# Which skill weights get their scale norm from TensorE Gram matmuls and which from VectorE maxima, with the step schedule moved to match

A Trainium2 kernel in raw Bass, reviewed for correctness before it was run.

## The reference

~~~python
import numpy as np
import jax
import jax.numpy as jnp
def _softmax(x, axis=-1):
    return jax.nn.softmax(x, axis=axis)
def _gelu(x):
    return jax.nn.gelu(x, approximate=True)
def _silu(x):
    return jax.nn.silu(x)
def _sigmoid(x):
    return jax.nn.sigmoid(x)
def _layernorm(x, axis=-1, eps=1e-05):
    m = jnp.mean(x, axis=axis, keepdims=True)
    v = jnp.var(x, axis=axis, keepdims=True)
    return (x - m) / jnp.sqrt(v + eps)
def _scatter_add(tgt, idx, src, axis=0):
    return tgt.at[idx].add(src)
def _segment_sum(src, seg, n):
    return jax.ops.segment_sum(src, seg, n)
kernel_name = 'mk_cond_resid_d1_seqx_r8_198ce9'
def setup_inputs(seed: int=0):
    np.random.seed(seed)
    _w = jnp.asarray
    def _rec_inputs():
        import jax
        import jax.numpy as jnp
        _rk = jax.random.key(seed)
        x = 7.22e-05 + 1 * jax.random.normal(jax.random.fold_in(_rk, 1), (32, 128, 128), jnp.float32)
        _lenS = 128 - jax.random.randint(jax.random.fold_in(_rk, 7), (32,), 0, max(1, 128 // 4) + 1, jnp.int32)
        _lenS2 = 128 - jax.random.randint(jax.random.fold_in(_rk, 8), (32,), 0, max(1, 128 // 4) + 1, jnp.int32)
        cond_8 = -0.104238 + 1.01173 * jax.random.normal(jax.random.fold_in(_rk, 11), (32, 8), jnp.float32)
        return (x, cond_8)
    x, cond_8 = _rec_inputs()
    def _L0_cond_setup():
        import jax, jax.numpy as jnp
        import numpy as np
        TOP_K = 2
        NUM_MOE_LAYERS = 12
        def _gemma_mlp(x, gate_w, up_w, down_w):
            g = jnp.einsum('bsh,hi->bsi', x, gate_w)
            u = jnp.einsum('bsh,hi->bsi', x, up_w)
            return jnp.einsum('bsi,ih->bsh', jax.nn.gelu(g, approximate=True) * u, down_w)
        key = jax.random.key(seed)
        ks = jax.random.split(key, 8)
        B, S, H, I, E = (32, 32, 128, 512, 8)
        std = 0.02
        return {'x': jax.random.normal(ks[0], (B, S, H), jnp.float32), 'router_logits': jax.random.normal(ks[1], (B, E), jnp.float32), 'skill_gate': jax.random.normal(ks[2], (E, H, I), jnp.float32) * std, 'skill_up': jax.random.normal(ks[3], (E, H, I), jnp.float32) * std, 'skill_down': jax.random.normal(ks[4], (E, I, H), jnp.float32) * std, 'shared_gate': jax.random.normal(ks[5], (H, I), jnp.float32) * std, 'shared_up': jax.random.normal(ks[6], (H, I), jnp.float32) * std, 'shared_down': jax.random.normal(ks[7], (I, H), jnp.float32) * std}
    _L0_cond_all = _L0_cond_setup()
    _L0_cond_in = {k: v for k, v in _L0_cond_all.items() if k in ('skill_gate', 'skill_up', 'skill_down', 'shared_gate', 'shared_up', 'shared_down')}
    del _L0_cond_all
    return {'x': x, 'cond_8': cond_8, 'L0_cond_skill_gate': _L0_cond_in['skill_gate'], 'L0_cond_skill_up': _L0_cond_in['skill_up'], 'L0_cond_skill_down': _L0_cond_in['skill_down'], 'L0_cond_shared_gate': _L0_cond_in['shared_gate'], 'L0_cond_shared_up': _L0_cond_in['shared_up'], 'L0_cond_shared_down': _L0_cond_in['shared_down']}
def reference(x, cond_8, L0_cond_skill_gate, L0_cond_skill_up, L0_cond_skill_down, L0_cond_shared_gate, L0_cond_shared_up, L0_cond_shared_down):
    import jax
    import jax.numpy as jnp
    def _L0_cond_ref(x, router_logits, skill_gate, skill_up, skill_down, shared_gate, shared_up, shared_down):
        import jax, jax.numpy as jnp
        import numpy as np
        TOP_K = 2
        NUM_MOE_LAYERS = 12
        def _gemma_mlp(x, gate_w, up_w, down_w):
            g = jnp.einsum('bsh,hi->bsi', x, gate_w)
            u = jnp.einsum('bsh,hi->bsi', x, up_w)
            return jnp.einsum('bsi,ih->bsh', jax.nn.gelu(g, approximate=True) * u, down_w)
        B = x.shape[0]
        E = skill_gate.shape[0]
        rw = jax.nn.softmax(router_logits.astype(jnp.float32), axis=-1)
        w, sel = jax.lax.top_k(rw, TOP_K)
        w = w / w.sum(axis=-1, keepdims=True)
        w = w.astype(x.dtype)
        scale = 1.0 / NUM_MOE_LAYERS
        w = scale * w + (1.0 - scale) * jax.lax.stop_gradient(w)
        dense_w = jnp.zeros((B, E), x.dtype).at[jnp.arange(B)[:, None], sel].add(w)
        def step(acc, params):
            g, u, d, we = params
            return (acc + we[:, None, None] * _gemma_mlp(x, g, u, d), None)
        out, _ = jax.lax.scan(step, jnp.zeros_like(x), (skill_gate, skill_up, skill_down, dense_w.T))
        out = out + _gemma_mlp(x, shared_gate, shared_up, shared_down)
        return out
    x = x + _L0_cond_ref(x, cond_8, L0_cond_skill_gate, L0_cond_skill_up, L0_cond_skill_down, L0_cond_shared_gate, L0_cond_shared_up, L0_cond_shared_down)
    return x
_drawn_inputs = setup_inputs
def setup_inputs(seed=0):
    import zlib
    import numpy as np
    out = dict(_drawn_inputs(seed))
    spreads = {}
    factors = {'cond_8': 7.115,
     'L0_cond_skill_gate': 6.409,
     'L0_cond_skill_up': 6.323,
     'L0_cond_skill_down': 6.326,
     'L0_cond_shared_gate': 4.734,
     'L0_cond_shared_up': 4.652,
     'L0_cond_shared_down': 4.649}
    for name, (base, spread) in spreads.items():
        noise = np.random.default_rng([zlib.crc32(name.encode()), seed]).standard_normal(out[name].shape)
        drawn = base * np.exp(spread * noise) if base else spread * noise
        out[name] = jnp.asarray(drawn.astype(out[name].dtype))
    for name, factor in factors.items():
        out[name] = (out[name] * factor).astype(out[name].dtype)
    return out
~~~

## The kernel before

This version passed the check below.

~~~python
from contextlib import ExitStack
import concourse.bass as bass
from concourse import mybir
ALU = mybir.AluOpType
ACT = mybir.ActivationFunctionType
AX = mybir.AxisListType
F32 = mybir.dt.float32
F16 = mybir.dt.float16
BF16 = mybir.dt.bfloat16
I32 = mybir.dt.int32
U32 = mybir.dt.uint32
P = 128
TOP_K = 2
NUM_MOE_LAYERS = 12
EXP_MASK = 0x3F800000
SCALE_FIELD = 204
INV_FIELD = 254 - SCALE_FIELD
ONE_EXP = float(2 ** 23)
HIDDEN_SHIFT = float(2.0 ** -43)
NORM_FLOOR = float(2.0 ** -40)
ROW_FLOOR = NORM_FLOOR / P
def build(nc, xT, cond, skills, shared, outT):
    B, E = cond.shape
    H = xT.shape[0]
    S = xT.shape[1] // B
    W = shared.shape[1]
    I = W // 3
    C = I // P
    GR = 512 // S
    G = B // GR
    GN = GR * S
    assert H == P and S == P and I == GN and C == 4 and G == 8 and E == 8
    GATE, UP, DOWN = 0, 1, 2
    SH = G * C
    SK = B * TOP_K
    STEPS = SH + SK
    LAG = 6
    NH = LAG + 1
    N32 = 4
    XF, XA = 2, 5
    NG = 3
    ctx = ExitStack()
    with ctx:
        def sb(name, shape, dt):
            return ctx.enter_context(nc.sbuf_tensor(name, shape, dt))
        def ps(name, shape, dt=F32):
            return ctx.enter_context(nc.psum_tensor(name, shape, dt))
        def sem(name):
            return ctx.enter_context(nc.semaphore(name))
        xT32 = sb("xT32", [P, B * S], F32)
        x2 = sb("x2", [P, B, 2, S], F16)
        wsh32 = sb("wsh32", [P, W], F32)
        wsh = sb("wsh", [P, 3, 2, I], F16)
        wsk32 = sb("wsk32", [P, 3 * E * I], F32)
        wsk = sb("wsk", [P, 3 * 2 * E * I], F16)
        gel = sb("gel", [P, NG, GN], F32)
        h32 = sb("h32", [P, N32, GN], F32)
        h2 = sb("h2", [P, NH, C, 2, S], F16)
        zeros = sb("zeros", [P, GN], BF16)
        ones = sb("ones", [P, P], BF16)
        ident = sb("ident", [P, P], F32)
        parts = sb("parts", [P, E // 2], F32)
        floor = sb("floor", [P, 3 + XF], BF16)
        diag = sb("diag", [P, P], BF16)
        DC, GC, UC, XC, KC = 0, 1, 2, 3, 3 + G
        NS = 6 + G
        n_all = sb("n_all", [P, NS], F32)
        top = sb("top", [P, NS], F32)
        top2 = sb("top2", [P, NS], BF16)
        e_bits = sb("e_bits", [P, NS], U32)
        s_bits = sb("s_bits", [P, NS], I32)
        i_bits = sb("i_bits", [P, NS], I32)
        sc = s_bits[:, :].bitcast(F32)
        inv = i_bits[:, :].bitcast(F32)
        sh_gate = sb("sh_gate", [P, G], F32)
        sh_factor = sb("sh_factor", [P, G], F32)
        sh_inv = sb("sh_inv", [P, G], F32)
        sk_gate = sb("sk_gate", [P, G], F32)
        sk_factor = sb("sk_factor", [P, B, TOP_K], F32)
        sk_inv = sb("sk_inv", [P, G], F32)
        up_inv = sb("up_inv", [P, 1], F32)
        tmp_g = sb("tmp_g", [P, G], F32)
        tmp_k = sb("tmp_k", [P, 2, G], F32)
        logits = sb("logits", [B, E], F32)
        neg_max = sb("neg_max", [B, 1], F32)
        expv = sb("expv", [B, E], F32)
        expsum = sb("expsum", [B, 1], F32)
        rsum = sb("rsum", [B, 1], F32)
        probs = sb("probs", [B, E], F32)
        top_v = sb("top_v", [B, 8], F32)
        top_i = sb("top_i", [B, 8], U32)
        pair = sb("pair", [B, 1], F32)
        rpair = sb("rpair", [B, 1], F32)
        w_raw = sb("w_raw", [B, TOP_K], F32)
        w_live = sb("w_live", [B, TOP_K], F32)
        route = sb("route", [B, 2 * TOP_K], F32)
        warm = sb("warm", [B, 2], F32)
        ones32 = sb("ones32", [B, P], F32)
        spread = sb("spread", [B, B, 2 * TOP_K], F32)
        wexp = sb("wexp", [P, B, TOP_K], F32)
        PER_WORD = 2 * GR
        digit = sb("digit", [1, G, PER_WORD], F32)
        digits = sb("digits", [1, G, PER_WORD], F32)
        words_f = sb("words_f", [1, G], F32)
        words = sb("words", [1, G], I32)
        g_ps = [ps(f"g_ps{k}", [P, GN]) for k in range(2)]
        u_ps = [ps(f"u_ps{k}", [P, GN]) for k in range(2)]
        o_ps = [ps(f"o_ps{k}", [P, GN]) for k in range(2)]
        n_ps = [ps(f"n_ps{k}", [P, GN]) for k in range(2)]
        cond_in = sem("cond_in")
        x_in = [sem(f"x_in{n}") for n in range(4)]
        sh_in = [sem(f"sh_in{q}") for q in range(3)]
        sk_in = [sem(f"sk_in{q}") for q in range(3)]
        zeros_ok = sem("zeros_ok")
        zeroed = sem("zeroed")
        consts = sem("consts")
        r_negmax = sem("r_negmax")
        r_exp = sem("r_exp")
        r_step = sem("r_step")
        r_spread = sem("r_spread")
        r_routed = sem("r_routed")
        r_wexp = sem("r_wexp")
        r_words = sem("r_words")
        top_ok = sem("top_ok")
        part_ok = sem("part_ok")
        gram_ok = sem("gram_ok")
        diag_ok = sem("diag_ok")
        norm_ok = sem("norm_ok")
        n_red = sem("n_red")
        s_step = sem("s_step")
        scaled = sem("scaled")
        t_step = sem("t_step")
        tab_sh = sem("tab_sh")
        tab_sk = sem("tab_sk")
        x_hi_ok = sem("x_hi_ok")
        x_lo_ok = sem("x_lo_ok")
        sh_hi_ok = sem("sh_hi_ok")
        sh_lo_ok = sem("sh_lo_ok")
        sk_hi_ok = sem("sk_hi_ok")
        sk_lo_ok = sem("sk_lo_ok")
        g_ready = sem("g_ready")
        u_ready = sem("u_ready")
        gelu_ok = sem("gelu_ok")
        h_ok = sem("h_ok")
        hi_ok = sem("hi_ok")
        first_down = sem("first_down")
        lo_ok = sem("lo_ok")
        group_done = sem("group_done")
        row_done = sem("row_done")
        group_added = sem("group_added")
        row_added = sem("row_added")
        stored = sem("stored")
        FIRST, X_NEXT, K_GATE, X_REST, K_UP, K_DOWN = range(6)
        K_OF = (K_GATE, K_UP, K_DOWN)
        GRAMS = (K_GATE, K_UP)
        COLS = [(DC, XC + XF), (XC + XF, XC + XA), (KC, KC + 1), (XC + XA, XC + G), (KC + 1, KC + 2), (KC + 2, KC + 3)]
        def group(t):
            return t // C
        TOP_AT = {1: (2,), 3: (3, 4), 10: (5,), 11: (6,), 12: (7,)}
        TOP_OF = {FIRST: 3 + XF, X_NEXT: 3 + XA, X_REST: 3 + G, K_DOWN: 4 + G}
        PART_AT = {16: 0, 18: 1, 20: 2, 22: 3}
        K_STEPS = [5, 10]
        MASK_AT = {3: X_NEXT, 9: K_GATE, 12: X_REST, 14: K_UP, 23: K_DOWN}
        SPREAD_AT = {4: X_NEXT, 11: K_GATE, 14: X_REST, 16: K_UP, 26: K_DOWN}
        ROUTE_AT = 6
        ROUTED_AT = 11
        TABLE_AT = {4: X_NEXT, 15: X_REST}
        SKILL_TABLES_AT = 27
        X_AT = {3: 0, 5: 2, 8: 3, 11: 4, 15: 5, 19: 6, 23: 7}
        X_NTH = {1: 1} | {j: n + 2 for n, j in enumerate(X_AT.values())}
        EG = 2
        PIECES = {12 + 2 * n: n for n in range(3 * E // EG)}
        def lag(t):
            return 3 if t < 12 else 4 if t < 18 else 5 if t < 24 else LAG
        def down_of(t):
            return t - lag(t)
        def x_part(j, part):
            return x2[:, j * GR:(j + 1) * GR, part, :]
        def x_full(j):
            return xT32[:, j * GN:(j + 1) * GN].rearrange("p (r s) -> p r s", r=GR)
        def piece_of(n):
            kind, g = divmod(n, E // EG)
            w = EG * I
            a = (kind * E // EG + g) * w
            hi, lo = ((2 * kind + part) * E * I + g * w for part in range(2))
            return kind, wsk32[:, a:a + w], wsk[:, hi:hi + w], wsk[:, lo:lo + w]
        wsk_bytes = wsk[:, :].bitcast(mybir.dt.uint8)
        def high_bits(ap):
            return ap.bitcast(BF16).rearrange("p (n two) -> p n two", two=2)[:, :, 1]
        def hidden_hi(t):
            return h2[:, t % NH, :, 0, :]
        def hidden_lo(t):
            return h2[:, t % NH, :, 1, :]
        def hidden_full(t):
            return h32[:, t % N32, :].rearrange("p (c s) -> p c s", c=C)
        block = ctx.enter_context(nc.Block())
        @block.sync
        def _(sp):
            sp.dma_start(logits[:, :], cond).then_inc(cond_in, 16)
            for q in (GATE, UP, DOWN):
                sp.dma_start(wsh32[:, q * I:(q + 1) * I], shared[:, q * I:(q + 1) * I]).then_inc(sh_in[q], 16)
            for n, (a, b) in enumerate(((1, XF), (XF, XA), (XA, G))):
                sp.dma_start(xT32[:, a * GN:b * GN], xT[:, a * GN:b * GN]).then_inc(x_in[1 + n], 16)
            for q in (GATE, UP, DOWN):
                sp.dma_start(wsk32[:, q * E * I:(q + 1) * E * I], skills[:, q * E * I:(q + 1) * E * I]).then_inc(sk_in[q], 16)
            for j in range(G - 1):
                sp.wait_ge(row_added, GR * (j + 1))
                sp.dma_start(outT[:, j * GN:(j + 1) * GN], xT32[:, j * GN:(j + 1) * GN]).then_inc(stored, 16)
            for a, b in ((B - GR, B - 1), (B - 1, B)):
                sp.wait_ge(row_added, b)
                sp.dma_start(outT[:, a * S:b * S], xT32[:, a * S:b * S]).then_inc(stored, 16)
            sp.wait_ge(stored, 16 * (G + 1))
        @block.gpsimd
        def _(pool):
            nc.gpsimd.memset(zeros[:, :], 0.0).then_inc(zeros_ok, 1)
            nc.gpsimd.memset(ones32[:, :], 1.0).then_inc(consts, 1)
            nc.gpsimd.memset(ones[:, :], 1.0).then_inc(consts, 1)
            nc.gpsimd.memset(floor[:, :], ROW_FLOOR).then_inc(consts, 1)
            nc.gpsimd.memset(ident[:, :], 0.0).then_inc(zeroed, 1)
            pool.wait_ge(zeroed, 1)
            nc.gpsimd.affine_select(out=ident[:, :], in_=ident[:, :], compare_op=ALU.not_equal, fill=1.0, base=0,
                                    pattern=[[-1, P]], channel_multiplier=1).then_inc(consts, 1)
            for m in range(PER_WORD):
                last = nc.gpsimd.memset(digit[:, :, m], float(8 ** m))
            last.then_inc(consts, 1)
            def shared_tables(n):
                a, b = (0 if n == FIRST else COLS[n][0] - XC), COLS[n][1] - XC
                nth = (FIRST, X_NEXT, X_REST).index(n) + 1
                pool.wait_ge(scaled, n + 1)
                if n == FIRST:
                    nc.gpsimd.tensor_scalar(up_inv[:, :], inv[:, UC:UC + 1], 1.0 / HIDDEN_SHIFT, None, ALU.mult).then_inc(t_step, 1)
                nc.gpsimd.tensor_scalar(sh_factor[:, a:b], sc[:, XC + a:XC + b], HIDDEN_SHIFT, sc[:, GC:GC + 1], ALU.mult, ALU.mult)
                nc.gpsimd.tensor_scalar(sh_gate[:, a:b], inv[:, XC + a:XC + b], inv[:, GC:GC + 1], None, ALU.mult)
                pool.wait_ge(t_step, nth)
                nc.gpsimd.tensor_scalar(tmp_g[:, a:b], inv[:, XC + a:XC + b], up_inv[:, 0:1], inv[:, DC:DC + 1],
                                        ALU.mult, ALU.mult).then_inc(t_step, 1)
                pool.wait_ge(t_step, nth + 1)
                nc.gpsimd.tensor_tensor(sh_inv[:, a:b], tmp_g[:, a:b], sh_gate[:, a:b], ALU.mult).then_inc(tab_sh, 1)
            def skill_tables():
                ix, sx = inv[:, XC:XC + G], sc[:, XC:XC + G]
                pool.wait_ge(scaled, K_DOWN + 1)
                nc.gpsimd.tensor_scalar(tmp_k[:, 0, :], sx, HIDDEN_SHIFT, sc[:, KC:KC + 1], ALU.mult, ALU.mult)
                nc.gpsimd.tensor_scalar(tmp_k[:, 1, :], ix, inv[:, KC + 1:KC + 2], 1.0 / HIDDEN_SHIFT, ALU.mult, ALU.mult)
                nc.gpsimd.tensor_scalar(sk_gate[:, :], ix, inv[:, KC:KC + 1], inv[:, KC + 2:KC + 3], ALU.mult, ALU.mult).then_inc(t_step, 1)
                pool.wait_ge(t_step, 5)
                nc.gpsimd.tensor_tensor(sk_inv[:, :], tmp_k[:, 1, :], sk_gate[:, :], ALU.mult).then_inc(t_step, 1)
                pool.wait_ge(t_step, 6)
                nc.gpsimd.tensor_scalar(sk_gate[:, :], ix, inv[:, KC:KC + 1], None, ALU.mult)
                pool.wait_ge(r_wexp, 1)
                nc.gpsimd.tensor_tensor(sk_factor[:, :, :].rearrange("p (j r) k -> p j (r k)", r=GR),
                                        tmp_k[:, 0, :].unsqueeze(2).broadcast_to([P, G, GR * TOP_K]),
                                        wexp[:, :, :].rearrange("p (j r) k -> p j (r k)", r=GR), ALU.mult).then_inc(tab_sk, 1)
            shared_tables(FIRST)
            for t in range(C, STEPS):
                pool.wait_ge(hi_ok, t - C + 1)
                if t in X_AT:
                    pool.wait_ge(x_lo_ok, X_NTH[X_AT[t]])
                if t in PIECES:
                    pool.wait_ge(sk_lo_ok, PIECES[t] + 1)
                nc.gpsimd.tensor_tensor(hidden_lo(t), hidden_full(t), hidden_hi(t), ALU.subtract).then_inc(lo_ok, 1)
                if t in TABLE_AT:
                    shared_tables(TABLE_AT[t])
                if t == SKILL_TABLES_AT:
                    skill_tables()
        @block.scalar
        def _(act):
            act.dma_start(xT32[:, 0:GN], xT[:, 0:GN]).then_inc(x_in[0], 16)
            act.wait_ge(consts, 1)
            nc.scalar.activation(warm[:, 0:1], ones32[:, 0:1], ACT.Exp)
            act.wait_ge(r_negmax, 1)
            act.wait_ge(cond_in, 16)
            nc.scalar.activation(expv[:, :], logits[:, :], ACT.Exp, bias=neg_max[:, 0:1],
                                 accum_out=expsum[:, :]).then_inc(r_exp, 1)
            nc.scalar.activation(warm[:, 1:2], ones32[:, 0:1], ACT.Gelu_apprx_tanh)
            def shared_high(q):
                col = (GC, UC, DC)[q]
                nc.scalar.activation(wsh[:, q, 0, :], wsh32[:, q * I:(q + 1) * I], ACT.Copy,
                                     scale=sc[:, col:col + 1]).then_inc(sh_hi_ok, 1)
            def gelu(t):
                act.wait_ge(g_ready, t + 1)
                if t < C:
                    scale = 1.0
                elif t < SH:
                    scale = sh_gate[:, group(t):group(t) + 1]
                else:
                    scale = sk_gate[:, (t - SH) // 8:(t - SH) // 8 + 1]
                nc.scalar.activation(gel[:, t % NG, :], g_ps[t % 2][:, :], ACT.Gelu_apprx_tanh,
                                     scale=scale).then_inc(gelu_ok, 1)
            def cast(t):
                act.wait_ge(h_ok, t + 1)
                nc.scalar.copy(hidden_hi(t), hidden_full(t)).then_inc(hi_ok, 1)
            def x_high(j):
                act.wait_ge(scaled, (FIRST if j < XF else X_NEXT if j < XA else X_REST) + 1)
                nc.scalar.activation(x_part(j, 0), x_full(j), ACT.Copy, scale=sc[:, XC + j:XC + j + 1]).then_inc(x_hi_ok, 1)
            def skill_high(n):
                kind, w, hi, _ = piece_of(n)
                act.wait_ge(scaled, K_OF[kind] + 1)
                nc.scalar.activation(hi, w, ACT.Copy, scale=sc[:, KC + kind:KC + kind + 1]).then_inc(sk_hi_ok, 1)
            for t in range(STEPS):
                if t == C:
                    act.wait_ge(tab_sh, 1)
                if t == 2 * C:
                    act.wait_ge(tab_sh, 2)
                if t == XA * C:
                    act.wait_ge(tab_sh, 3)
                if t == SH:
                    act.wait_ge(tab_sk, 1)
                gelu(t)
                if t == 2:
                    act.wait_ge(scaled, FIRST + 1)
                    shared_high(GATE)
                    x_high(1)
                    shared_high(UP)
                if t == 3:
                    shared_high(DOWN)
                if t > C:
                    cast(t - 1)
                if t in X_AT:
                    x_high(X_AT[t])
                if t in PIECES:
                    skill_high(PIECES[t])
            cast(STEPS - 1)
        @block.vector
        def _(dve):
            def tops(col, src):
                nc.vector.tensor_reduce(top[:, col:col + 1], src, AX.X, ALU.max, apply_absolute_value=True).then_inc(top_ok, 1)
            def top_shared(q):
                dve.wait_ge(sh_in[q], 16)
                tops((GC, UC, DC)[q], wsh32[:, q * I:(q + 1) * I])
            def top_x(j):
                dve.wait_ge(x_in[0 if j == 0 else 1 if j < XF else 2 if j < XA else 3], 16)
                tops(XC + j, xT32[:, j * GN:(j + 1) * GN])
            def part_top(n):
                if n == 0:
                    dve.wait_ge(sk_in[DOWN], 16)
                nc.vector.tensor_reduce(parts[:, n:n + 1], wsk32[:, (2 * E + 2 * n) * I:(2 * E + 2 * n + 2) * I], AX.X, ALU.max,
                                        apply_absolute_value=True).then_inc(part_ok, 1)
            def mask(n):
                a, b = COLS[n]
                if n == K_DOWN:
                    dve.wait_ge(part_ok, E // 2)
                    tops(KC + DOWN, parts[:, :])
                if n not in GRAMS:
                    dve.wait_ge(top_ok, TOP_OF[n])
                    nc.vector.tensor_tensor(top2[:, a:b], top[:, a:b], top[:, a:b], ALU.mult).then_inc(diag_ok, 1)
                else:
                    kind = K_OF.index(n)
                    dve.wait_ge(gram_ok, kind + 1)
                    nc.vector.scalar_tensor_tensor(out=diag[:, :], in0=n_ps[0][:, 0:P], scalar=NORM_FLOOR,
                                                   in1=ident[:, :], op0=ALU.add, op1=ALU.mult).then_inc(diag_ok, 1)
            def scales(n):
                a, b = COLS[n]
                dve.wait_ge(norm_ok, n + 1)
                norm = n_ps[1][:, 0:b - a]
                if n in GRAMS:
                    norm = n_all[:, a:b]
                    nc.vector.tensor_reduce(norm, n_ps[1][:, 0:P], AX.X, ALU.max).then_inc(n_red, 1)
                    dve.wait_ge(n_red, K_OF.index(n) + 1)
                nc.vector.tensor_scalar(e_bits[:, a:b], norm.bitcast(U32), 1, EXP_MASK,
                                        ALU.logical_shift_right, ALU.bitwise_and).then_inc(s_step, 1)
                dve.wait_ge(s_step, n + 1)
                nc.vector.tensor_scalar(i_bits[:, a:b], e_bits[:, a:b], 1.0, INV_FIELD * ONE_EXP, ALU.mult, ALU.add)
                nc.vector.tensor_scalar(s_bits[:, a:b], e_bits[:, a:b], -1.0, SCALE_FIELD * ONE_EXP,
                                        ALU.mult, ALU.add).then_inc(scaled, 1)
                dve.wait_ge(scaled, n + 1)
            def x_low(j):
                dve.wait_ge(x_hi_ok, X_NTH[j])
                nc.vector.scalar_tensor_tensor(out=x_part(j, 1), in0=x_full(j), scalar=sc[:, XC + j:XC + j + 1],
                                               in1=x_part(j, 0), op0=ALU.mult, op1=ALU.subtract).then_inc(x_lo_ok, 1)
            def skill_low(n):
                kind, w, hi, lo = piece_of(n)
                dve.wait_ge(sk_hi_ok, n + 1)
                nc.vector.scalar_tensor_tensor(out=lo, in0=w, scalar=sc[:, KC + kind:KC + kind + 1], in1=hi,
                                               op0=ALU.mult, op1=ALU.subtract).then_inc(sk_lo_ok, 1)
            def shared_low(q, n):
                col = (GC, UC, DC)[q]
                dve.wait_ge(sh_hi_ok, n)
                nc.vector.scalar_tensor_tensor(out=wsh[:, q, 1, :], in0=wsh32[:, q * I:(q + 1) * I],
                                               scalar=sc[:, col:col + 1], in1=wsh[:, q, 0, :],
                                               op0=ALU.mult, op1=ALU.subtract).then_inc(sh_lo_ok, 1)
            def hidden(t):
                if t == C:
                    dve.wait_ge(tab_sh, 1)
                if t == XF * C:
                    dve.wait_ge(tab_sh, 2)
                if t == XA * C:
                    dve.wait_ge(tab_sh, 3)
                if t == SH:
                    dve.wait_ge(tab_sk, 1)
                dve.wait_ge(gelu_ok, t + 1)
                dve.wait_ge(u_ready, t + 1)
                if t < C:
                    nc.vector.tensor_tensor(h32[:, t % N32, :], gel[:, t % NG, :], u_ps[t % 2][:, :], ALU.mult).then_inc(h_ok, 1)
                    return
                if t - N32 < C:
                    dve.wait_ge(first_down, t - N32 + 1)
                else:
                    dve.wait_ge(lo_ok, t - N32 - C + 1)
                if t < SH:
                    factor = sh_factor[:, group(t):group(t) + 1]
                else:
                    b, k = divmod(t - SH, TOP_K)
                    factor = sk_factor[:, b, k:k + 1]
                nc.vector.scalar_tensor_tensor(out=h32[:, t % N32, :], in0=gel[:, t % NG, :], scalar=factor,
                                               in1=u_ps[t % 2][:, :], op0=ALU.mult, op1=ALU.mult).then_inc(h_ok, 1)
            def add_group(n):
                j = group(n * C)
                cols = xT32[:, j * GN:(j + 1) * GN]
                if n == 0:
                    dve.wait_ge(first_down, C)
                else:
                    dve.wait_ge(group_done, n)
                scale = 1.0 if n == 0 else sh_inv[:, j:j + 1]
                nc.vector.scalar_tensor_tensor(out=cols, in0=o_ps[n % 2][:, :], scalar=scale, in1=cols,
                                               op0=ALU.mult, op1=ALU.add).then_inc(group_added, 1)
            def add_row(b):
                cols = xT32[:, b * S:(b + 1) * S]
                dve.wait_ge(row_done, b + 1)
                dve.wait_ge(group_added, 1 + b // GR)
                nc.vector.scalar_tensor_tensor(out=cols, in0=o_ps[b % 2][:, 0:S], scalar=sk_inv[:, b // GR:b // GR + 1],
                                               in1=cols, op0=ALU.mult, op1=ALU.add).then_inc(row_added, 1)
            def probabilities():
                dve.wait_ge(r_exp, 1)
                nc.vector.reciprocal(rsum[:, :], expsum[:, :]).then_inc(r_step, 1)
                dve.wait_ge(r_step, 1)
                nc.vector.tensor_scalar(probs[:, :], expv[:, :], rsum[:, 0:1], None, ALU.mult).then_inc(r_step, 1)
                dve.wait_ge(r_step, 2)
                nc.vector.max(top_v[:, :], probs[:, :]).then_inc(r_step, 1)
                dve.wait_ge(r_step, 3)
                nc.vector.max_index(top_i[:, :], top_v[:, :], probs[:, :]).then_inc(r_step, 1)
                nc.vector.tensor_tensor(pair[:, :], top_v[:, 0:1], top_v[:, 1:2], ALU.add).then_inc(r_step, 1)
            def routing_weights():
                dve.wait_ge(r_step, 5)
                nc.vector.tensor_copy(route[:, TOP_K:], top_i[:, 0:TOP_K]).then_inc(r_step, 1)
                nc.vector.reciprocal(rpair[:, :], pair[:, :]).then_inc(r_step, 1)
                dve.wait_ge(r_step, 7)
                nc.vector.tensor_scalar(w_raw[:, :], top_v[:, 0:TOP_K], rpair[:, 0:1], None, ALU.mult).then_inc(r_step, 1)
                dve.wait_ge(r_step, 8)
                nc.vector.tensor_scalar(w_live[:, :], w_raw[:, :], 1.0 / NUM_MOE_LAYERS, None, ALU.mult).then_inc(r_step, 1)
                dve.wait_ge(r_step, 9)
                nc.vector.scalar_tensor_tensor(out=route[:, 0:TOP_K], in0=w_raw[:, :], scalar=1.0 - 1.0 / NUM_MOE_LAYERS,
                                               in1=w_live[:, :], op0=ALU.mult, op1=ALU.add).then_inc(r_step, 1)
            def routing_spread():
                dve.wait_ge(r_step, 10)
                for q in range(2 * TOP_K):
                    nc.vector.tensor_scalar(spread[:, :, q], ident[0:B, 0:B], route[:, q:q + 1], None, ALU.mult).then_inc(r_spread, 1)
            def routed_tables():
                routed = n_ps[1][:, P:P + 2 * TOP_K * B].rearrange("p (b q) -> p b q", b=B)
                dve.wait_ge(r_routed, 1)
                nc.vector.tensor_copy(wexp[:, :, :], routed[:, :, 0:TOP_K]).then_inc(r_wexp, 1)
                nc.vector.tensor_tensor(digits[:, :, :].rearrange("p j (r k) -> p (j r) k", k=TOP_K), routed[0:1, :, TOP_K:],
                                        digit[:, :, :].rearrange("p j (r k) -> p (j r) k", k=TOP_K), ALU.mult).then_inc(r_words, 1)
                dve.wait_ge(r_words, 1)
                nc.vector.tensor_reduce(words_f[:, :], digits[:, :, :], AX.X, ALU.add).then_inc(r_words, 1)
                dve.wait_ge(r_words, 2)
                nc.vector.tensor_copy(words[:, :], words_f[:, :]).then_inc(r_words, 1)
            dve.wait_ge(cond_in, 16)
            nc.vector.tensor_reduce(neg_max[:, :], logits[:, :], AX.X, ALU.max, negate=True).then_inc(r_negmax, 1)
            dve.wait_ge(consts, 5)
            probabilities()
            for q in (GATE, UP, DOWN):
                top_shared(q)
            top_x(0)
            top_x(1)
            mask(FIRST)
            for t in range(STEPS):
                hidden(t)
                if t - 1 in X_AT:
                    x_low(X_AT[t - 1])
                if t - 1 in PIECES:
                    skill_low(PIECES[t - 1])
                if t == 0:
                    scales(FIRST)
                if t in PART_AT:
                    part_top(PART_AT[t])
                if t in TOP_AT:
                    for j in TOP_AT[t]:
                        top_x(j)
                if t == 2:
                    shared_low(GATE, 1)
                    x_low(1)
                    shared_low(UP, 2)
                if t == C:
                    shared_low(DOWN, 3)
                if t in SPREAD_AT:
                    scales(SPREAD_AT[t])
                if t in MASK_AT:
                    mask(MASK_AT[t])
                if t == C - 1:
                    routing_weights()
                    routing_spread()
                if t == ROUTED_AT:
                    routed_tables()
                if t == 7:
                    add_group(0)
                n, c = divmod(down_of(t - 1), C)
                if c == C - 1 and 1 <= n < G and down_of(t - 1) != down_of(t - 2):
                    add_group(n)
                b, k = divmod(t - SH - LAG - 1, TOP_K)
                if k == TOP_K - 1 and b >= 0:
                    add_row(b)
            for b in range((STEPS - SH - LAG - 1) // TOP_K, B):
                add_row(b)
        @block.tensor
        def _(pe):
            def keep_warm(n):
                for _ in range(n):
                    nc.tensor.matmul(g_ps[1][:, :], zeros[:, 0:P], zeros[:, :], start=True, stop=True)
            def gram(out, src, start):
                n = src.shape[1] // P
                for i in range(n):
                    block_ap = high_bits(src[:, i * P:(i + 1) * P])
                    last = nc.tensor.matmul(out, block_ap, block_ap, start=(start and i == 0), stop=(i == n - 1),
                                            skip_group_check=True)
                return last
            def spread_norms(n):
                a, b = COLS[n]
                pe.wait_ge(diag_ok, n + 1)
                if n not in GRAMS:
                    sums = n_ps[1][:, 0:b - a]
                    nc.tensor.matmul(sums, ones[:, :], floor[:, 0:b - a], start=True, stop=False)
                    nc.tensor.matmul(sums, ones[:, :], top2[:, a:b], start=False, stop=True).then_inc(norm_ok, 1)
                else:
                    nc.tensor.matmul(n_ps[1][:, 0:P], ones[:, :], diag[:, :], start=True, stop=True).then_inc(norm_ok, 1)
            def gate_up_first(c, q):
                out = (g_ps, u_ps)[q][c % 2][:, :]
                if c >= 2:
                    pe.wait_ge(gelu_ok if q == GATE else h_ok, c - 1)
                nc.tensor.matmul(out, wsh32[:, q * I + c * P:q * I + (c + 1) * P], xT32[:, 0:GN],
                                 start=True, stop=True).then_inc((g_ready, u_ready)[q], 1)
            def down_first(c):
                pe.wait_ge(h_ok, c + 1)
                nc.tensor.matmul(o_ps[0][:, :], wsh32[:, DOWN * I + c * P:DOWN * I + (c + 1) * P],
                                 h32[:, c % N32, :], start=(c == 0), stop=(c == C - 1)).then_inc(first_down, 1)
            def half_shared(t, q):
                j, c = group(t), t % C
                xh, xl = x_part(j, 0), x_part(j, 1)
                out = (g_ps, u_ps)[q][t % 2][:, :].rearrange("p (r s) -> p r s", r=GR)
                w_hi, w_lo = (wsh[:, q, part, c * P:(c + 1) * P] for part in range(2))
                pe.wait_ge(gelu_ok if q == GATE else h_ok, t - 1)
                if t == C:
                    pe.wait_ge(sh_lo_ok, q + 1)
                if c == 0 and q == GATE:
                    pe.wait_ge(x_lo_ok, X_NTH[j])
                nc.tensor.matmul(out, w_hi, xh, start=True, stop=False)
                nc.tensor.matmul(out, w_hi, xl, start=False, stop=False)
                nc.tensor.matmul(out, w_lo, xh, start=False, stop=True).then_inc((g_ready, u_ready)[q], 1)
            def down_shared(t):
                n, c = divmod(t, C)
                out = o_ps[n % 2][:, :].rearrange("p (r s) -> p r s", r=GR)
                w_hi, w_lo = (wsh[:, DOWN, part, c * P:(c + 1) * P] for part in range(2))
                if t == C:
                    pe.wait_ge(sh_lo_ok, DOWN + 1)
                if c == 0 and n >= 2:
                    pe.wait_ge(group_added, n - 1)
                pe.wait_ge(lo_ok, t - C + 1)
                nc.tensor.matmul(out, w_hi, hidden_hi(t), start=(c == 0), stop=False)
                nc.tensor.matmul(out, w_hi, hidden_lo(t), start=False, stop=False)
                last = nc.tensor.matmul(out, w_lo, hidden_hi(t), start=False, stop=(c == C - 1))
                if c == C - 1:
                    last.then_inc(group_done, 1)
            def weights(at, kind, part, c):
                return wsk_bytes[:, bass.ds(at + 2 * ((2 * kind + part) * E * I + c * P), 2 * P)].bitcast(F16)
            def half_skill(t, kind, at):
                b = (t - SH) // TOP_K
                xh, xl = x2[:, b, 0, :], x2[:, b, 1, :]
                w_hi, w_lo = ([weights(at, kind, part, c) for c in range(C)] for part in range(2))
                for ap in w_hi + w_lo:
                    pe.lower_ap(ap, for_matmul_weights=True)
                pe.wait_ge(gelu_ok if kind == GATE else h_ok, t - 1)
                for c in range(C):
                    cols = (g_ps, u_ps)[kind][t % 2][:, c * S:(c + 1) * S]
                    nc.tensor.matmul(cols, w_hi[c], xh, start=True, stop=False)
                    nc.tensor.matmul(cols, w_hi[c], xl, start=False, stop=False)
                    last = nc.tensor.matmul(cols, w_lo[c], xh, start=False, stop=True)
                last.then_inc((g_ready, u_ready)[kind], 1)
            def down_skill(t, at):
                b, k = divmod(t - SH, TOP_K)
                out = o_ps[b % 2][:, 0:S]
                w_hi, w_lo = ([weights(at, DOWN, part, c) for c in range(C)] for part in range(2))
                for ap in w_hi + w_lo:
                    pe.lower_ap(ap, for_matmul_weights=True)
                if k == 0 and b >= 2:
                    pe.wait_ge(row_added, b - 1)
                if k == 0 and b < 2:
                    pe.wait_ge(group_added, G - 1 + b)
                pe.wait_ge(lo_ok, t - C + 1)
                for c in range(C):
                    hi, lo = h2[:, t % NH, c, 0, :], h2[:, t % NH, c, 1, :]
                    nc.tensor.matmul(out, w_hi[c], hi, start=(k == 0 and c == 0), stop=False)
                    nc.tensor.matmul(out, w_hi[c], lo, start=False, stop=False)
                    last = nc.tensor.matmul(out, w_lo[c], hi, start=False, stop=(k == TOP_K - 1 and c == C - 1))
                if k == TOP_K - 1:
                    last.then_inc(row_done, 1)
            pe.wait_ge(zeros_ok, 1)
            keep_warm(8)
            pe.wait_ge(x_in[0], 16)
            pe.wait_ge(sh_in[GATE], 16)
            gate_up_first(0, GATE)
            pe.wait_ge(sh_in[UP], 16)
            gate_up_first(0, UP)
            gate_up_first(1, GATE)
            gate_up_first(1, UP)
            pe.wait_ge(consts, 3)
            spread_norms(FIRST)
            gate_up_first(2, GATE)
            gate_up_first(2, UP)
            pe.wait_ge(sh_in[DOWN], 16)
            down_first(0)
            for t in range(2, SH):
                if t >= C:
                    half_shared(t, GATE)
                    if down_of(t) >= C and down_of(t) != down_of(t - 1):
                        down_shared(down_of(t))
                    if t - C < 2:
                        down_first(t - 2)
                    if t in SPREAD_AT:
                        spread_norms(SPREAD_AT[t])
                    half_shared(t, UP)
                elif t == C - 1:
                    gate_up_first(t, GATE)
                    gate_up_first(t, UP)
                    down_first(1)
                for kind in range(2):
                    n = t - K_STEPS[kind]
                    if 0 <= n < 4:
                        if n == 0:
                            pe.wait_ge(sk_in[kind], 16)
                        if n == 0 and kind:
                            pe.wait_ge(diag_ok, K_OF[kind - 1] + 1)
                        a = (kind * E + 2 * n) * I
                        for half in range(2):
                            last = gram(n_ps[0][:, 0:P], wsk32[:, a + half * I:a + (half + 1) * I],
                                        n == 0 and half == 0)
                        if n == 3:
                            last.then_inc(gram_ok, 1)
                if t == ROUTE_AT:
                    pe.wait_ge(r_spread, 2 * TOP_K)
                    pe.wait_ge(s_step, X_NEXT + 1)
                    nc.tensor.matmul(n_ps[1][:, P:P + 2 * TOP_K * B], ones32[:, :], spread[:, :, :].rearrange("p b q -> p (b q)"),
                                     start=True, stop=True).then_inc(r_routed, 1)
            pe.wait_ge(r_words, 3)
            _, word = nc.values_load_multi_w_load_instructions(
                words[0:1, :], engines=[pe.engine], min_val=0, max_val=8 ** PER_WORD - 1,
                skip_runtime_bounds_check_because="eight numbers of 0 to E - 1, three bits each")
            def shifted(t):
                n, m = divmod(t - SH, PER_WORD)
                s = word[n] >> (3 * m)
                pe.lower_val(s)
                return s
            def masked(s):
                e = s & (E - 1)
                pe.lower_val(e)
                return e
            def offset(e):
                a = e * (2 * I)
                pe.lower_val(a)
                return a
            at = {SH: offset(masked(shifted(SH)))}
            for t in range(SH, STEPS):
                if t == SH:
                    pe.wait_ge(sk_lo_ok, 2 * E // EG)
                    pe.wait_ge(x_lo_ok, G)
                more = t + 1 < STEPS
                if more:
                    ahead = shifted(t + 1)
                half_skill(t, GATE, at[t])
                if more:
                    ahead = masked(ahead)
                if more:
                    at[t + 1] = offset(ahead)
                if t - LAG < SH:
                    down_shared(t - LAG)
                else:
                    if t - LAG == SH:
                        pe.wait_ge(sk_lo_ok, 3 * E // EG)
                    down_skill(t - LAG, at[t - LAG])
                half_skill(t, UP, at[t])
            for t in range(STEPS - LAG, STEPS):
                down_skill(t, at[t])
def kernel(x, cond_8, L0_cond_skill_gate, L0_cond_skill_up, L0_cond_skill_down, L0_cond_shared_gate,
           L0_cond_shared_up, L0_cond_shared_down):
    import numpy as np
    import concourse.bacc as bacc
    from concourse.bass_utils import run_bass_kernel_spmd
    x, cond = np.asarray(x), np.ascontiguousarray(cond_8)
    sg, su, sd = np.asarray(L0_cond_skill_gate), np.asarray(L0_cond_skill_up), np.asarray(L0_cond_skill_down)
    hg, hu, hd = np.asarray(L0_cond_shared_gate), np.asarray(L0_cond_shared_up), np.asarray(L0_cond_shared_down)
    B, S, H = x.shape
    E, _, I = sg.shape
    C = I // 128
    xT = np.ascontiguousarray(x.transpose(2, 0, 1).reshape(H, B * S))
    skills = np.ascontiguousarray(np.concatenate(
        [sg.transpose(1, 0, 2).reshape(128, -1), su.transpose(1, 0, 2).reshape(128, -1),
         sd.reshape(E, C, 128, H).transpose(2, 0, 1, 3).reshape(128, -1)], axis=1))
    shared = np.ascontiguousarray(np.concatenate([hg, hu, hd.reshape(C, 128, H).transpose(1, 0, 2).reshape(128, C * H)], axis=1))
    arrays = {"xT": xT, "cond": cond, "skills": skills, "shared": shared}
    nc = bacc.Bacc("TRN2", target_bir_lowering=False, num_devices=1)
    aps = {n: nc.dram_tensor(n, a.shape, mybir.dt.from_np(a.dtype), kind="ExternalInput").ap() for n, a in arrays.items()}
    outT = nc.dram_tensor("outT", xT.shape, F32, kind="ExternalOutput").ap()
    build(nc, aps["xT"], aps["cond"], aps["skills"], aps["shared"], outT)
    got = run_bass_kernel_spmd(nc, [arrays], core_ids=[0]).results[0]["outT"]
    return np.ascontiguousarray(got.reshape(H, B, S).transpose(1, 2, 0))
~~~

## The change

The gate skill weights are needed first, so their power-of-two scale now comes from VectorE row maxima, taken as soon as their load lands. TensorE Gram products give the norms of the up and down skill weights instead. The scale batches for the skill weights then finish no later than before and mostly earlier. The fp16 splitting of the skill weights and the building of the skill tables start sooner, with activation splits moved to the steps in between.

~~~diff
--- before.py
+++ after.py
@@ -151,26 +151,26 @@
         row_added = sem("row_added")
         stored = sem("stored")
         FIRST, X_NEXT, K_GATE, X_REST, K_UP, K_DOWN = range(6)
         K_OF = (K_GATE, K_UP, K_DOWN)
-        GRAMS = (K_GATE, K_UP)
+        GRAMS = (K_UP, K_DOWN)
         COLS = [(DC, XC + XF), (XC + XF, XC + XA), (KC, KC + 1), (XC + XA, XC + G), (KC + 1, KC + 2), (KC + 2, KC + 3)]
         def group(t):
             return t // C
         TOP_AT = {1: (2,), 3: (3, 4), 10: (5,), 11: (6,), 12: (7,)}
-        TOP_OF = {FIRST: 3 + XF, X_NEXT: 3 + XA, X_REST: 3 + G, K_DOWN: 4 + G}
-        PART_AT = {16: 0, 18: 1, 20: 2, 22: 3}
-        K_STEPS = [5, 10]
-        MASK_AT = {3: X_NEXT, 9: K_GATE, 12: X_REST, 14: K_UP, 23: K_DOWN}
-        SPREAD_AT = {4: X_NEXT, 11: K_GATE, 14: X_REST, 16: K_UP, 26: K_DOWN}
+        TOP_OF = {FIRST: 3 + XF, X_NEXT: 3 + XA, X_REST: 4 + G, K_GATE: 4 + XA}
+        PART_AT = {5: (GATE, 0), 6: (GATE, 1), 7: (GATE, 2), 8: (GATE, 3)}
+        K_STEPS = {K_UP: 9, K_DOWN: 16}
+        MASK_AT = {3: X_NEXT, 8: K_GATE, 12: X_REST, 14: K_UP, 20: K_DOWN}
+        SPREAD_AT = {4: X_NEXT, 10: K_GATE, 14: X_REST, 16: K_UP, 22: K_DOWN}
         ROUTE_AT = 6
         ROUTED_AT = 11
         TABLE_AT = {4: X_NEXT, 15: X_REST}
-        SKILL_TABLES_AT = 27
-        X_AT = {3: 0, 5: 2, 8: 3, 11: 4, 15: 5, 19: 6, 23: 7}
+        SKILL_TABLES_AT = 24
+        X_AT = {3: 0, 5: 2, 8: 3, 12: 4, 16: 5, 20: 6, 24: 7}
         X_NTH = {1: 1} | {j: n + 2 for n, j in enumerate(X_AT.values())}
         EG = 2
-        PIECES = {12 + 2 * n: n for n in range(3 * E // EG)}
+        PIECES = {11 + 2 * n: n for n in range(3 * E // EG)}
         def lag(t):
             return 3 if t < 12 else 4 if t < 18 else 5 if t < 24 else LAG
         def down_of(t):
             return t - lag(t)
@@ -329,24 +329,24 @@
                 tops((GC, UC, DC)[q], wsh32[:, q * I:(q + 1) * I])
             def top_x(j):
                 dve.wait_ge(x_in[0 if j == 0 else 1 if j < XF else 2 if j < XA else 3], 16)
                 tops(XC + j, xT32[:, j * GN:(j + 1) * GN])
-            def part_top(n):
+            def part_top(kind, n):
                 if n == 0:
-                    dve.wait_ge(sk_in[DOWN], 16)
-                nc.vector.tensor_reduce(parts[:, n:n + 1], wsk32[:, (2 * E + 2 * n) * I:(2 * E + 2 * n + 2) * I], AX.X, ALU.max,
-                                        apply_absolute_value=True).then_inc(part_ok, 1)
+                    dve.wait_ge(sk_in[kind], 16)
+                nc.vector.tensor_reduce(parts[:, n:n + 1], wsk32[:, (kind * E + 2 * n) * I:(kind * E + 2 * n + 2) * I],
+                                        AX.X, ALU.max, apply_absolute_value=True).then_inc(part_ok, 1)
             def mask(n):
                 a, b = COLS[n]
-                if n == K_DOWN:
+                if n in K_OF and n not in GRAMS:
+                    kind = K_OF.index(n)
                     dve.wait_ge(part_ok, E // 2)
-                    tops(KC + DOWN, parts[:, :])
+                    tops(KC + kind, parts[:, :])
                 if n not in GRAMS:
                     dve.wait_ge(top_ok, TOP_OF[n])
                     nc.vector.tensor_tensor(top2[:, a:b], top[:, a:b], top[:, a:b], ALU.mult).then_inc(diag_ok, 1)
                 else:
-                    kind = K_OF.index(n)
-                    dve.wait_ge(gram_ok, kind + 1)
+                    dve.wait_ge(gram_ok, GRAMS.index(n) + 1)
                     nc.vector.scalar_tensor_tensor(out=diag[:, :], in0=n_ps[0][:, 0:P], scalar=NORM_FLOOR,
                                                    in1=ident[:, :], op0=ALU.add, op1=ALU.mult).then_inc(diag_ok, 1)
             def scales(n):
                 a, b = COLS[n]
@@ -354,9 +354,9 @@
                 norm = n_ps[1][:, 0:b - a]
                 if n in GRAMS:
                     norm = n_all[:, a:b]
                     nc.vector.tensor_reduce(norm, n_ps[1][:, 0:P], AX.X, ALU.max).then_inc(n_red, 1)
-                    dve.wait_ge(n_red, K_OF.index(n) + 1)
+                    dve.wait_ge(n_red, GRAMS.index(n) + 1)
                 nc.vector.tensor_scalar(e_bits[:, a:b], norm.bitcast(U32), 1, EXP_MASK,
                                         ALU.logical_shift_right, ALU.bitwise_and).then_inc(s_step, 1)
                 dve.wait_ge(s_step, n + 1)
                 nc.vector.tensor_scalar(i_bits[:, a:b], e_bits[:, a:b], 1.0, INV_FIELD * ONE_EXP, ALU.mult, ALU.add)
@@ -471,9 +471,9 @@
                     skill_low(PIECES[t - 1])
                 if t == 0:
                     scales(FIRST)
                 if t in PART_AT:
-                    part_top(PART_AT[t])
+                    part_top(*PART_AT[t])
                 if t in TOP_AT:
                     for j in TOP_AT[t]:
                         top_x(j)
                 if t == 2:
@@ -620,19 +620,19 @@
                 elif t == C - 1:
                     gate_up_first(t, GATE)
                     gate_up_first(t, UP)
                     down_first(1)
-                for kind in range(2):
-                    n = t - K_STEPS[kind]
+                for batch in GRAMS:
+                    kind = K_OF.index(batch)
+                    n = t - K_STEPS[batch]
                     if 0 <= n < 4:
                         if n == 0:
                             pe.wait_ge(sk_in[kind], 16)
-                        if n == 0 and kind:
-                            pe.wait_ge(diag_ok, K_OF[kind - 1] + 1)
+                        if n == 0 and batch == K_DOWN:
+                            pe.wait_ge(diag_ok, K_UP + 1)
                         a = (kind * E + 2 * n) * I
                         for half in range(2):
-                            last = gram(n_ps[0][:, 0:P], wsk32[:, a + half * I:a + (half + 1) * I],
-                                        n == 0 and half == 0)
+                            last = gram(n_ps[0][:, 0:P], wsk32[:, a + half * I:a + (half + 1) * I], n == 0 and half == 0)
                         if n == 3:
                             last.then_inc(gram_ok, 1)
                 if t == ROUTE_AT:
                     pe.wait_ge(r_spread, 2 * TOP_K)
~~~

## The check

The check is the build for the chip, then a run in the instruction-level simulator with its race detector on. The run must end, and the outputs must be finite and agree with the reference within bounds. The ways it can end:

A. it passes
B. a data race: two accesses to the same memory (SBUF, PSUM or DRAM) that nothing orders, a PSUM bank conflict among them
C. a semaphore race: a wait that different increments can meet, or an increment or clear that is not ordered with a wait and can change what the wait sees
D. deadlock or hang: instructions wait on each other for ever, whether the build finds the cycle, the simulator stops, or the run times out
E. NaN or inf turns up in an output or on the way
F. wrong values: finite, but they differ from the reference by more than the check allows
G. a read of memory that was never written or still holds another tile's data, or an access out of bounds
H. the build refuses the kernel: no space, an operand or instruction that the hardware rules do not allow, or a check of the builder such as low-precision accumulation
I. the chip stops the program with an error

## The review, before the run

The edit moves work between engines and renumbers steps, so the main risks are counts that no longer match, PSUM banks `n_ps[0]` and `n_ps[1]`, the reuse of `diag`, and a cycle among the per-step waits.

**top_ok.** Five increments come before `mask(FIRST)`. Steps 1 and 3 bring it to 8, which `X_NEXT` waits for. At step 8 `mask(K_GATE)` adds the reduction over `parts`, giving 9 = `4 + XA`. Steps 10, 11 and 12 give 12 = `4 + G` for `X_REST`, and `TOP_AT` runs before `MASK_AT` within a step. All increments are on VectorE.

**part_ok.** There are four increments, at steps 5 to 8, against one wait for `E // 2` = 4. At step 8 `PART_AT` runs before `MASK_AT`. The slice `(kind * E + 2 * n) * I` covers the whole gate block.

**diag_ok, norm_ok, s_step, scaled.** Masks run at 3, 8, 12, 14, 20 and spreads at 4, 10, 14, 16, 22, both in the order of batch numbers 1 to 5. The `n + 1` waits therefore still name the right batch. `gram_ok` and `n_red` now use `GRAMS.index(n) + 1`, giving 1 for up and 2 for down, which matches the order of the PE increments (steps 12 and 19).

**n_ps[0].** Only Grams write it. Up runs at PE steps 9–12 and VectorE reads it at step 14 after `gram_ok` 1. The down Gram at step 16 restarts the bank only after `pe.wait_ge(diag_ok, K_UP + 1)`, and that increment sits on the reading instruction.

**n_ps[1].** Each `spread_norms(n)` waits for `mask(n)`, which VectorE issues after `scales(n-1)` ended on its `scaled` wait. At step 14 `scales(X_REST)` comes before `mask(K_UP)` in the loop body.

The routing product in columns 128–255 is written at PE step 6 and read at VectorE step 11. The gate spread between them, at PE step 10, starts a new group in that bank. As the Trainium skill's PSUM page says, that clears written-bits and leaves the data. The next PE write to the bank, `X_REST`, needs `diag_ok` 4 from VectorE step 12, after `routed_tables`.

**diag.** It is written at step 14 and read by PE at step 16. It is rewritten at step 20, after `scales(K_UP)` waited for `norm_ok` 5 at step 16.

**wsk32 loads.** VectorE waits for `sk_in[GATE]` in `part_top`, and ScalarE inherits that through `scaled` 3. PE waits for the up and down loads before their Grams. VectorE inherits those through `gram_ok`, and ScalarE through `scaled` 5 and 6.

**Pieces.** `PIECES` occupies odd steps 11 to 33. Piece 0 needs `scaled` 3 (VectorE step 10), piece 4 at 19 needs `scaled` 5 (step 16), and piece 8 at 27 needs `scaled` 6 (step 22). PE wants eight pieces at step 32, and VectorE finishes the eighth at step 26. It wants twelve at step 38, and VectorE finishes the last at step 34.

**Activation splits.** Groups 4 to 7 finish `x_low` at VectorE steps 13, 17, 21, 25 and are needed by PE at 16, 20, 24, 28. `X_NTH` keeps the same order. `add_group(4)` rewrites `xT32` only at step 26, so the split reads are long past.

**Pool waits.** Pool step 12 waits for `x_low(4)`, which follows `hidden(13)`. That in turn needs only `lo_ok` 6, the low half of step 9, so there is no cycle. Step 11 with piece 0 needs `hidden(12)`, which needs the low half of step 8. `skill_tables` at 24 waits for `scaled` 6 from step 22, and `t_step` 5 and 6 still follow the third shared table.

**Numerics.** Scaled norms stay below 2^14.5. Row maxima bound every gate column, and the Gram diagonal bounds every up and down column. The hidden value stays under about 2^(58−43) = 2^15, inside fp16. For Gaussian weights the gate norm is about 42σ where the Gram gave about 66σ, and down is the reverse, so precision barely moves. `inv` still cancels `sc` exactly.

**Shapes.** Single-column `top2[:, 11:12]` and `n_ps[1][:, 0:1]` follow the path the down weights used before. `n_all` columns 12 and 13 fit in `NS` = 14.

The place that deserves the least trust is `n_ps[1]` around steps 10–14, where routing results and norms share one bank. Its order holds by the lines above.

Chances: A 93%, B 2%, C 1%, D 1.5%, E 0.3%, F 1.2%, G 0.4%, H 0.5%, I 0.1%.

Forecast: A

## The result

The version passed the check. It also gave the right result on a Trainium2 chip.

## An earlier try

An earlier version of this change failed with a data race:

~~~text
PsumBankConflict: PSUM bank conflict (core 0): PE WRITE(n_ps1) and the earlier DVE READ(n_ps1) both use PSUM bank 7, partitions 0-31, and nothing orders them: the earlier instruction is DVE instruction #77 and engine PE is only synchronized with DVE instructions through #74. Two engines may not access one 2048-byte PSUM bank within the same 32-partition quadrant at the same time, reads included and whether or not their bytes overlap (here partitions 0-127 on DVE and 0-127 on PE): the bank is one single-ported RAM per partition and the hardware does not arbitrate. On trn2 the NEFF runs to completion and NRT reports TRAINIUM_NC_ERROR_TYPE_PSUM_COLLISION (NRT_EXEC_COMPLETED_WITH_ERR, code 1004), a colliding read can return corrupted data and a colliding Activation or DVE write is mostly dropped; measured for every pairing of a PE write, an Activation read or write and a DVE read or write in one block, clean across quadrants and across banks. Order the two with a semaphore wait, or put them on different banks. (neuron-cc's scheduler fences such pairs, in a pass concourse does not run; Tile serializes the accesses to each PSUM bank.)
[cut]
~~~

From that version to this one:

~~~diff
--- before.py
+++ after.py
@@ -159,13 +159,13 @@
         TOP_AT = {1: (2,), 3: (3, 4), 10: (5,), 11: (6,), 12: (7,)}
         TOP_OF = {FIRST: 3 + XF, X_NEXT: 3 + XA, X_REST: 4 + G, K_GATE: 4 + XA}
         PART_AT = {5: (GATE, 0), 6: (GATE, 1), 7: (GATE, 2), 8: (GATE, 3)}
-        K_STEPS = {K_UP: 9, K_DOWN: 14}
-        MASK_AT = {3: X_NEXT, 8: K_GATE, 12: X_REST, 13: K_UP, 18: K_DOWN}
-        SPREAD_AT = {4: X_NEXT, 10: K_GATE, 14: X_REST, 15: K_UP, 20: K_DOWN}
+        K_STEPS = {K_UP: 9, K_DOWN: 16}
+        MASK_AT = {3: X_NEXT, 8: K_GATE, 12: X_REST, 14: K_UP, 20: K_DOWN}
+        SPREAD_AT = {4: X_NEXT, 10: K_GATE, 14: X_REST, 16: K_UP, 22: K_DOWN}
         ROUTE_AT = 6
         ROUTED_AT = 11
         TABLE_AT = {4: X_NEXT, 15: X_REST}
-        SKILL_TABLES_AT = 23
+        SKILL_TABLES_AT = 24
         X_AT = {3: 0, 5: 2, 8: 3, 12: 4, 16: 5, 20: 6, 24: 7}
         X_NTH = {1: 1} | {j: n + 2 for n, j in enumerate(X_AT.values())}
         EG = 2
~~~

## Which parts matter

Each of these was run through the same check:

- the change without its part at lines 347 to 358 (from `kind = K_OF.index(n)`) of the kernel before: deadlocked ("DeadlockException: Deadlock detected! / simulate(): machine quiescent with 24 timeline(s) still parked — deadlock: /   core 0 I-143: parked on SemWait { wait: SyncWait { sync_type: semaphore, id: 142, ant_name: Some("hi_ok"), wait_mode: sem_ge_imm, wait_value: Some(12), wait_reg: None }, receive_overhead_ns: 8 }")

## Why

**The shared bank.** The riskiest place is `n_ps[1]`, which PE writes for every scale batch and VectorE reads in `scales`. PE's explicit guard for a scale batch's write there is `pe.wait_ge(diag_ok, n + 1)` in `spread_norms`; the routing write at step 6 waits for `s_step` instead. That guard says `mask(n)` has run. It protects the bank only if VectorE issues `mask(n)` after `scales(n - 1)` has read it.

In this version the order is scales(1) at step 4 and mask(2) at 8, then 10 and 12, 14 and 14, and 16 and 20. The tie at step 14 is decided by the loop body: `if t in SPREAD_AT` stands above `if t in MASK_AT`. `scales` also ends with `dve.wait_ge(scaled, n + 1)`.

**The earlier try** shows the slip. It had K_UP masked at step 13 while `scales(X_REST)` stayed at step 14. At PE step 15 `spread_norms(K_UP)` waited for `diag_ok` 5, which step 13 had already given.

VectorE engine instructions, counted from 1 without waits, reach 67 at the end of step 11. Step 12 has `hidden`, `skill_low(0)`, `top_x(7)` and `mask(X_REST)`, 68 to 71. Step 13 has `hidden`, `x_low(4)` and `mask(K_UP)`, 72 to 74. Step 14 has `hidden`, `skill_low(1)` and the exponent read of `scales(X_REST)`, 75 to 77.

The tool names a read at #77 and synchronization through #74, exactly these two. One step's difference in `MASK_AT` removed the ordering.

**The renumbered counters.** Up is now the first Gram and down the second, so the waits became `GRAMS.index(n) + 1`. The run without that part deadlocked. With the old index, `mask(K_UP)` at VectorE step 14 waits for `gram_ok` 2. PE gives `gram_ok` 1 at step 12 and the second only at step 19. Before step 19 it must pass `spread_norms(K_UP)` at step 16, which waits for `diag_ok` 5 from that same mask.

The parked wait that the tool prints is further down the chain: `hi_ok` 12 is Pool's wait at step 15. It needs `cast(15)`, hence `hidden(15)`, which stands behind the stuck mask on VectorE.

The same part also restored the old `n_red` index. By the code, `scales(K_UP)` would then wait for 2 after one increment. That wait comes later in VectorE's order and was not run alone.

**n_ps[0] and diag.** The down Gram restarts `n_ps[0]` at PE step 16. `spread_norms(K_UP)` has already waited for `diag_ok` 5 in that step, so `pe.wait_ge(diag_ok, K_UP + 1)` repeats a wait here. In the earlier try the Gram began at step 14, ahead of that spread, and the line carried the order alone. `diag` is rewritten at step 20, after `scales(K_UP)` saw `norm_ok` 5 at step 16.

**Routing values.** PE writes the gate norm into the bank that holds the unread routing product. Its `start=True` clears written-bits, not data, so columns 128–255 survive. The next PE write needs `diag_ok` 4, after `routed_tables` in VectorE's order.

**Maxima counts.** `top_ok` is 8, 9 and 12 at the three later waits, matching `3 + XA`, `4 + XA` and `4 + G`. Leaving `X_REST` at `3 + G` would have let `top2` be formed before the last maximum was known to be complete; not run.

**Not settled.** No run isolates the new `TOP_OF` values, the piece and split schedule, or the numerics of the swapped norms. The pass covers them together. Whether the change is faster is not shown.

## On a chip

The version gave the right result on a Trainium2 chip, so little is left open for these inputs. That result alone would not prove the bank order: the Trainium skill's PSUM page says collisions depend on the two engines' accesses overlapping in time, so here the order rests on the semaphore lines and the race detector's pass.

## The review in hindsight

The forecast was right, and the deciding step was the one sentence that checked every spread against the preceding scale batch: "Each `spread_norms(n)` waits for `mask(n)`, which VectorE issues after `scales(n-1)` ended on its `scaled` wait." It went on to the one pair that shares a step and settled it by the loop body: "At step 14 `scales(X_REST)` comes before `mask(K_UP)`". The earlier try failed on exactly that pair, and the review had named `n_ps[1]` around steps 10–14 as the place of least trust.

The `gram_ok` and `n_red` recount was the other check that mattered, since the run with the old indices deadlocked.

One small incompleteness remains. For `n_ps[0]` the review credited only the explicit wait before the down Gram and did not mention that the spread earlier in the same PE step already makes it.

## What to carry to other kernels

When a hand-written schedule is renumbered, find for each shared PSUM bank the semaphore wait that admits each next write, and check that its increment can come only after the previous read on the reading engine has completed; one step earlier was enough for a bank conflict here. Where the two fall in the same trip, the order of the statements in the loop body decides which is issued first. When the producers of a counted semaphore change, recount every wait by order of production: an index kept from the old numbering waited here for an increment that stood, in the producer's own order, behind a wait on the waiting engine, and the run deadlocked.
